# A change to a kernel

A Trainium2 kernel in raw Bass. Each change is traced through the code before it is run; then its result is given, and at the end why.

## The inputs

The reference program's inputs, by name, type and shape:

~~~text
L0_attn_a_hidden_states: float32 [8, 256, 256]
L0_attn_a_wq: float32 [256, 256]
L0_attn_a_wk: float32 [256, 256]
L0_attn_a_wv: float32 [256, 256]
L0_attn_a_wo: float32 [256, 256]
L0_attn_a_bern_u: float32 [1, 16]
L0_attn_b_wq: float32 [256, 3072]
L0_attn_b_wkv_a: float32 [256, 128]
L0_attn_b_wkv_b: float32 [64, 4096]
L0_attn_b_wo: float32 [2048, 256]
L0_attn_b_kv_norm_scale: float32 [64]
L0_ffn_W_gate: float32 [16, 256]
L0_ffn_W_qkv: float32 [768, 256]
~~~

## The kernel

This version passes the check below. Parts that the changes do not touch are left out, as marked.

~~~python
import itertools
from contextlib import ExitStack
import concourse.bass as bass
from concourse import mybir
B, T, D, H = 8, 256, 256, 16
P = 128
NT = T // P
NC = D // P
HD = D // H
NOPE, ROPE, VD, LORA = 128, 64, 128, 64
QH = NOPE + ROPE
SB, RB = T // 10, T // 2
E_TOK = T - RB
KA = SB + RB
KA_PAD = RB + 32
# ... lines 16 to 35 stand in the diff
C_SINB = C_COSB + NT * ROPE
C_END = C_SINB + NT * ROPE
C_ALL = C_END + 2 * T
F_V, F_K, F_G = D, 2 * D, 3 * D
F_COLS = 3 * D + H
# ... lines 41 to 52 left out
def hybrid_layers_kernel(nc, x_in, a_wT, a_woT, a_u, f_wT, b_wqn, b_wqp, b_wkT, b_wvT, b_wo, b_wkva,
# ... lines 54 to 57 left out
    AX = mybir.AxisListType
    ds = bass.ds
    ctx = ExitStack()
    with ctx:
        def sb(name, shape, dt=f32, stack=ctx):
            return stack.enter_context(nc.sbuf_tensor(name, shape, dt))
        def sem(name):
            return ctx.enter_context(nc.semaphore(name))
        x_all = sb("x_all", [P, B * NT * D])
        cst = sb("cst", [P, C_END])
        cst16 = sb("cst16", [H, D + P + 1])
        ident_bf = sb("ident_bf", [P, P], bf16)
        mask_bf = sb("mask_bf", [P, P], bf16)
        big_pos = sb("big_pos", [P, 1])
        big_neg = sb("big_neg", [P, 1])
        expo = sb("expo", [P, NT])
# ... lines 74 to 80 left out
        x_lo = sb("x_lo", [P, NC, TX], f32r)
        f_hi = sb("f_hi", [P, NC, F_COLS], f32r)
# ... lines 83 to 90 stand in the diff
        inv_sum = sb("inv_sum", [P, 4, NT])
        weights = sb("weights", [P, 12 * 3 * P])
# ... lines 93 to 99 stand in the diff
        arena = sb("arena", [P, ARENA])
        ident = cst[:, C_ID:C_ID + P]
        probs = weights[:, 0:4 * 3 * P].rearrange("p (h k) -> p h k", h=4)
        probsT = weights[:, 4 * 3 * P:].rearrange("p (h q) -> p h q", h=8)
        ps = [ctx.enter_context(nc.psum_tensor(f"bank{i}", [P, 512], f32)) for i in range(8)]
        ps_s, ps_t, ps_o, ps_a, ps_b = ps[0:3], ps[3:5], ps[5], ps[6], ps[7]
        p1, p2, ps_r = ps[0:2], ps[2:4], ps[4]
        s_const, s_rope = sem("constants_loaded"), sem("rotation_tables_loaded")
        s_x0, s_x = sem("first_x_loaded"), sem("x_loaded")
        s_wk, s_wq, s_wv = sem("a_keys_loaded"), sem("a_queries_loaded"), sem("a_values_loaded")
        s_wf, s_id = sem("f_loaded"), sem("identity_loaded")
        s_w = sem("small_weights_loaded")
        s_fill, s_shift = sem("stack_fills_done"), sem("shift_rows_filled")
        s_dfill = sem("dve_fills_done")
        s_arena = sem("arena_initialised")
        s_split, s_fsplit = sem("a_weights_split"), sem("f_weights_split")
        s_low, s_expo = sem("a_weights_low"), sem("exponent_filled")
# ... lines 117 to 129 stand in the diff
                      gate=11, gate_exp=1, s_ps=STEPS, maxed=STEPS, sT_ps=STEPS, exp=STEPS, causal=STEPS)]
        sf.append({**sf[0], "past": B})
        sm = signals("attn_b", "b", kva_ps=1, kva=3, rms=2, k_tok=2, k_odd=1, kT_ps=1, kT=1, qa_ps=4, qa_out=4, qr_ps=4,
                     qr_dve=4, qr_out=4, q_got=128, normed=2 * H, wo_ps=H // 2, scores=H, maxed=H,
                     exp=H, pT_ps=H, copied=H, oT=H // 2, o_ps=H // 2)
        def at(s, name, b, n):
            per = s["per"][name]
            return s[name], b * per + ((s["past"] + 1) * per + n)
        def wait_apart(eng, signal, value):
            eng.wait_ge(signal, value)
        def wait_since(eng, s, name, b, n):
            signal, value = at(s, name, b, n)
            if value > 0:
                eng.wait_ge(signal, value)
# ... lines 144 to 147 left out
        def halves(p):
            return p[:, :].rearrange("p (t d) -> p t d", t=2)
        scope_a, scope_b, scope_c = ExitStack(), ExitStack(), ExitStack()
# ... lines 151 to 157 stand in the diff
        rep_lo = sb("rep_lo", [P, NC, P], f32r, scope_a)
        scope_a.close()
# ... lines 160 to 170 left out
        def cut(*shapes):
            lo, views = 0, []
# ... lines 173 to 191 left out
        def room(lo):
            _, nm, nm_row, lg, g_s, g_d, g_e, g_eq, g_hot, g_hotv, g_pick, kv_sh, pT_more = cut(
# ... lines 194 to 197 left out
        sa.update(nm=nm, nm_row=nm_row)
# ... lines 199 to 203 left out
        rope2 = q_lo[:, :, :].bitcast(f32)
        h_pos = rope1
        def pe_staged(c, x):
            return st_pe[:, c, W_ABS:].rearrange("p (h x f) -> p h x f", x=2, f=ROPE // 2)[:, :, x, :]\
# ... lines 208 to 218 stand in the diff
        def mm3(out_ap, lhs, rhs, stop=True):
            (lh, ll), (rh, rl) = lhs, rhs
            steps = [(l, r, c) for c in range(NC) for l, r in ((lh, rh), (lh, rl), (ll, rh))]
            for i, (l, r, c) in enumerate(steps):
# ... lines 223 to 268 left out
        def act_shift_hi(s, b, o):
# ... lines 270 to 272 left out
            act.activation(s["nm_row"][0:2 * OCT, 0, o, :].bitcast(f32r), nm_bank(s, b, o), ACT.Copy)\
                .then_inc(s["nm_hi"], 1)
        def dve_shift_lo(s, b, o):
            v = nc.vector
            v.wait_ge(*at(s, "nm_hi", b, o + 1))
            nm_row = s["nm_row"]
            v.tensor_tensor(nm_row[0:2 * OCT, 1, o, :].bitcast(f32r), nm_bank(s, b, o), nm_row[0:2 * OCT, 0, o, :],
                            ALU.subtract).then_inc(s["nm_lo"], 1)
        def sp_put_shift(s, b, o):
# ... lines 282 to 309 stand in the diff
            act.wait_ge(*at(s, "r_ps", b, o))
            act.activation(oT[:, :, :].rearrange("p i q -> p (i q)"), ps_o[:, :], ACT.Copy).then_inc(s["oT"], 1)
        def pe_turn_out(s, b, o):
            for i in range(4):
                last = nc.tensor.transpose(ps_r[:, i * P:(i + 1) * P], oT[:, i // 2, i % 2 * P:(i % 2 + 1) * P], ident)
            last.then_inc(s["r_ps"], 1)
        def dve_quotients(s, b, o):
# ... lines 317 to 323 left out
            for g in range(2):
                lo = (o * OCT + g * G) * HD
# ... lines 326 to 345 left out
        def steps_beside_b(h):
            return [(n // STEPS - 2, n % STEPS) for n in range(3 * h // 2, 3 * (h + 1) // 2)]
        def spread_bank(b):
            return (ps_b if b < B - 1 else ps_o)[:, 0:D]
        def there(b):
# ... lines 351 to 364 stand in the diff
                    eng.sem_inc(s[name], n)
        blk = ctx.enter_context(nc.Block())
        @blk.sync
        def _(sp):
# ... lines 369 to 371 left out
            sp.dma_start(cst[:, 0:C_COS], consts[:, 0:C_COS]).then_inc(s_id, 16)
            sp.dma_start(st_a[:, :, A_K:A_V], a_cols[:, :, 2 * D:3 * D]).then_inc(s_wk, 16)
            sp.dma_start(st_a[:, :, 0:A_K], a_cols[:, :, 0:D]).then_inc(s_wq, 16)
            sp.dma_start(cst[:, C_COS:C_COSB], consts[:, C_COS:C_COSB]).then_inc(s_rope, 16)
            sp.dma_start(st_a[:, :, A_V:A_COLS], a_cols[:, :, 4 * D:5 * D]).then_inc(s_wv, 16)
            sp.dma_start(cst16[:, 0:D + P], consts16).then_inc(s_const, 16)
            sp.dma_start(cst16[:, D + P:D + P + 1], a_u).then_inc(s_const, 16)
            sp.dma_start(cst[:, C_COSB:C_END], consts[:, C_COSB:C_END]).then_inc(s_const, 16)
# ... lines 380 to 382 left out
            sp.dma_start(wo_a[:, :, :], a_woT.rearrange("(c p) n -> p c n", p=P)).then_inc(s_w, 16)
            sp.dma_start(st_f, f_cols).then_inc(s_wf, 16)
            sp.dma_start(norm_bc[:, :], b_norm.partition_broadcast(P)).then_inc(s_w, 16)
# ... lines 386 to 402 stand in the diff
                def store(b):
                    sp.wait_ge(*at(s, "x_done", b, 1))
# ... lines 405 to 416 stand in the diff
                        store(b - 2)
# ... lines 418 to 432 left out
            def place_rotated(b):
                sp.wait_ge(*at(sm, "qr_out", b, 4))
                wait_since(sp, sm, "scores", b - 2, H)
                for j in range(4):
                    for x in range(2):
                        row = (1 - j % 2) * LORA + x * (ROPE // 2)
# ... lines 439 to 441 left out
            for s, b, k in steps_af():
# ... lines 443 to 448 left out
                if s is not sa and (b, k) == (B - 1, 11):
                    sp.wait_ge(b_lo, 6)
                    sp.dma_start(rope_b, consts[:, C_END:C_ALL].rearrange("p (n t) -> p n t", n=2)).then_inc(b_rope, 16)
# ... lines 452 to 457 left out
            sp.wait_ge(s_out, 16 * B)
        @blk.gpsimd
        def _(pool):
# ... lines 461 to 469 stand in the diff
            y_flat = y[:, :, :].rearrange("p t d -> p (t d)")
            zero = g.to_reg(0.0)
            def rotated(b, n):
                r1, r2, f = (rot1, rot2, q_f) if n == "q" else (krot1, krot2, k_f)
                n_t, table = (T, C_SIN) if n == "q" else (KA_PAD, C_SINK)
# ... lines 475 to 480 left out
                pool.wait_ge(*at(sa, "q_last" if n == "q" else "e_ps", b, 0))
                g.tensor_tensor(f, r1, r2, ALU.add).then_inc(sa[n + "_f"], 1)
            def last_query(b):
                pool.wait_ge(*at(sa, "q_f", b, 1))
                pool.wait_ge(*at(sa, "e_ps", b, 0))
                for c in range(NC):
                    g.tensor_scalar(q_bd[:, c, :], cst[:, C_HM + c * H:C_HM + (c + 1) * H],
                                    q_f[:, c, T - 1:T], None, ALU.mult).then_inc(sa["q_last"], 1)
# ... lines 489 to 496 stand in the diff
                g.tensor_tensor(x_lo[:, :, :], hT, x_hi[:, :, :].bitcast(f32), ALU.subtract).then_inc(sa["x_lo"], 1)
            def guard(b, o, j):
                pool.wait_ge(*at(sa, "exp", b, o * ITEMS + (j + 2 if j else 1)))
# ... lines 500 to 509 stand in the diff
                    low(b + 1, "k")
# ... lines 511 to 528 left out
            def ffn(s):
                def keys_of_f(b):
# ... lines 531 to 541 stand in the diff
                    pool.wait_ge(*at(s, "exp", b, k + 1))
                    g.affine_select(part, part, [[0, n], [1, P]], ALU.is_ge, zero, base=0, channel_multiplier=-1)\
# ... lines 544 to 590 left out
            for b in range(B + 2):
                for k in range(STEPS):
                    step_g(b, k)
        @blk.scalar
# ... lines 595 to 609 stand in the diff
            act.wait_ge(s_wq, 16)
            split_turned(a_hi, st_a, 0, s_split)
            def exp_a(b, o, i):
                n = o * ITEMS + i
                act.wait_ge(*at(sa, "sT_ps", b, n + 1))
                wait_since(act, sa, "o_ps", b - 1, o + 1)
                into = psT[:, o, :] if i == FIRST_KEYS else pT[o * G + i - (i > FIRST_KEYS)]
                a.activation(into, p2[n % 2][:, :], ACT.Exp, scale=-1.0).then_inc(sa["exp"], 1)
            def high(b, n):
# ... lines 619 to 626 stand in the diff
                act.wait_ge(*at(sa, n + "_rot1", b, 1))
                for into, of in ((slice(0, P // 2), slice(P // 2, P)), (slice(P // 2, P), slice(0, P // 2))):
                    last = a.activation(r[into], halves(bank)[of, :, 0:n_t], ACT.Copy)
                last.then_inc(sa[n + "_swap"], 1)
            def small_values(b):
                wait_since(act, sa, "o_ps", b - 3, 2)
                blocks = v_blk[:, b % 3].rearrange("p g (j c) -> p g j c", j=G)
                for j in range(G):
                    rows = slice(j * VC, j * VC + SB)
                    last = a.activation(blocks[rows, :, j, 0:HD],
# ... lines 637 to 648 stand in the diff
                if k == 2 and there(b + 1):
# ... lines 650 to 652 left out
                if (b, k) == (2, 3):
                    act.wait_ge(s_wf, 16)
                    split_turned(f_hi, st_f, 0, s_fsplit)
                    a.activation(f_hi[:, :, D:F_COLS], st_f[:, :, D:F_COLS], ACT.Copy).then_inc(s_fsplit, 1)
# ... lines 657 to 699 left out
            def ffn(s):
                def exp(b, k):
                    act.wait_ge(*at(s, "sT_ps", b, k + 1))
                    if b == 0:
                        act.wait_ge(*(at(sa, "o_ps", B - 1, 1 + (k >= G)) if s is sf[0] else at(sm, "o_ps", B - 1, H // 2)))
                    wait_since(act, s, "o_ps", b - 1, k // 6 + 1)
                    a.activation(s["pT"][(STEPS * b + k) % N_PT], p2[k % 2][:, :], ACT.Exp).then_inc(s["exp"], 1)
                def step(b, k):
                    if s is sf[0] and (b, k) == (-1, 0):
# ... lines 709 to 719 stand in the diff
                    if k == 4 and there(b - 2):
# ... lines 721 to 729 left out
                        act_x_hi(s, b + 2)
# ... lines 731 to 737 stand in the diff
                return step
            def weights_b(k):
                if k in (1, 2):
                    if k == 1:
                        act.wait_ge(s_stage, 16 * N_STAGED)
                    if k == 1:
                        a.activation(wb_hi[:, :, 0:W_ABS], st_pe[:, :, 0:W_ABS], ACT.Copy).then_inc(b_hi, 1)
# ... lines 745 to 811 left out
        def _(dve):
# ... lines 813 to 819 left out
            def fill_values():
                dve.wait_ge(s_arena, 6)
                for i in range(3):
                    v.memset(v_big[:, i, :, HD:HD + 1], 1.0).then_inc(s_arena, 1)
                    blocks = v_blk[:, i].rearrange("p g (j c) -> p g j c", j=G)
                    for j in range(G):
                        v.memset(blocks[j * VC:j * VC + SB, :, j, HD:HD + 1], 1.0).then_inc(s_arena, 1)
                dve.wait_ge(s_arena, N_ARENA)
# ... lines 828 to 835 stand in the diff
                dve.wait_ge(s_dfill, N_DVE_FILLS - 3)
                for m in v_sh:
# ... lines 838 to 846 stand in the diff
                split_turned(a_lo, st_a, a_hi, n, s_low)
            def split_values():
                dve.wait_ge(s_split, 3)
                v.tensor_tensor(a_lo[:, :, A_V:A_COLS], st_a[:, :, A_V:A_COLS], a_hi[:, :, A_V:A_COLS].bitcast(f32),
                                ALU.subtract).then_inc(s_low, 1)
# ... lines 852 to 872 left out
            def guard_first(b, o):
                dve.wait_ge(*at(sa, "exp", b, o * ITEMS + FIRST_KEYS + 1))
                v.tensor_scalar(psT[:, o, :], psT[:, o, :], 0.0, None, ALU.max).then_inc(sa["guard_first"], 1)
            def maximum_a(b, k):
# ... lines 877 to 885 stand in the diff
                v.tensor_scalar(nm[:, o, :], nm[:, o, :], CLAMP, -CLAMP, ALU.min, ALU.max).then_inc(sa["clamped"], 1)
            def rotate(b, n):
                n_t, r, bank, table = (T, rot1, ps_b, C_COS) if n == "q" else (KA_PAD, krot1, ps_a, C_COSK)
                dve.wait_ge(*at(sa, n + "_ps", b, 1))
                dve.wait_ge(*at(sa, n + "_f", b, 0))
                v.tensor_tensor(r, halves(bank)[:, :, 0:n_t],
                                cst[:, table:table + n_t].unsqueeze(1).to_broadcast([P, NC, n_t]),
                                ALU.mult).then_inc(sa[n + "_rot1"], 1)
            def rotated_first(n):
                r1, r2, f = (rot1, rot2, q_f) if n == "q" else (krot1, krot2, k_f)
                n_t, table = (T, C_SIN) if n == "q" else (KA_PAD, C_SINK)
# ... lines 897 to 901 left out
            def low_first(n):
                f, hi, lo = (q_f, q_hi, q_lo) if n == "q" else (k_f, k_hi, k_lo)
# ... lines 904 to 945 left out
            def add_to_values(b):
                dve.wait_ge(*at(sa, "b_ps", b, 1))
                dve.wait_ge(*at(sa, "v_big", b, 1))
                into = v_big[:, b % 3, :, 0:HD]
                v.tensor_tensor(into, into, spread_bank(b).rearrange("p (h d) -> p h d", h=H),
                                ALU.add).then_inc(sa["v_done"], 1)
            def step_a(b, k):
# ... lines 953 to 1018 left out
                if there(b):
                    maximum_a(b, k)
                    if k % OCT == OCT - 1:
                        clamp(b, k // OCT)
# ... lines 1023 to 1037 stand in the diff
                                           bank.rearrange("p (h d) -> p h d", h=H),
                                           hot[:, t, :].unsqueeze(2).to_broadcast([P, H, HD]), ALU.mult)
                def prepare_f(b, k):
# ... lines 1041 to 1043 left out
                    elif k == 4:
                        dve.wait_ge(*at(s, "q_hi", b, 1))
# ... lines 1046 to 1131 left out
            def rotary(dst, src, cos, sin, heads_dim):
                hr = ROPE // 2
                shape = [P, heads_dim, ROPE]
# ... lines 1135 to 1175 left out
            def maxima_b(b, h):
                dve.wait_ge(*at(sm, "scores", b, h + 1))
                dve.wait_ge(*at(sm, "pT_ps", b, h - 3))
                for t in range(NT):
                    part = slice(t * P, t * P + (t + 1) * P)
# ... lines 1181 to 1228 left out
        def _(pe):
            mm, transpose = nc.tensor.matmul, nc.tensor.transpose
# ... lines 1231 to 1244 stand in the diff
                    pe.wait_ge(*at(sa, f"shift{o}", b, 32))
                pe.wait_ge(*at(sa, "exp", b, n - 1))
                for g in range(2):
# ... lines 1248 to 1255 stand in the diff
                                  skip_group_check=True)
                last.then_inc(sa["sT_ps"], 1)
            def turn_maxima_a(b, o):
# ... lines 1259 to 1262 left out
                transpose(nm_bank(sa, b, o), nm[:, o, :], ident).then_inc(sa["nm_ps"], 1)
# ... lines 1264 to 1307 left out
            def project_a(b, n, c):
# ... lines 1309 to 1314 left out
                lo, n_t = (T - RB, KA_PAD) if n == "k" else (0, T)
# ... lines 1316 to 1346 left out
            def step_a(b, k):
# ... lines 1348 to 1351 left out
                    pe.wait_ge(s_low, 2)
                if (b, k) == (-1, 7):
# ... lines 1354 to 1361 stand in the diff
                    scores_aT(b - 1, k // OCT, ITEM_STEPS[k % OCT])
                if k == 15 and there(b + 2) and b != -1 or (b, k) == (0, 0):
# ... lines 1364 to 1395 left out
                    attend_a(b - 1, 0)
                if k == 14 and there(b - 1):
# ... lines 1398 to 1415 stand in the diff
                    if k % 6 == 0:
# ... lines 1417 to 1423 stand in the diff
                    if s is sf[0] and b == 0:
                        pe.wait_ge(*(at(sa, "y", B - 1, 3) if o else at(sa, "oT", B - 2, 2)))
                    elif s is sf[0] and (b, o) == (1, 0):
# ... lines 1427 to 1429 left out
                    transpose(nm_bank(s, b, o), s["nm"][:, o, :], ident).then_inc(s["nm_ps"], 1)
                def attend_f(b, o, part):
# ... lines 1432 to 1437 left out
                    for j in range(G):
                        rows = ps_o[j * VC:(j + 1) * VC, :]
# ... lines 1440 to 1468 left out
                def prepare_f(b, k):
# ... lines 1470 to 1473 left out
                    elif k == 8:
                        pe.wait_ge(*at(s, "k_sel", b, 1))
                        for t in range(NT):
                            last = mm3(halves(ps_a)[:, t, :], cols(X, t * P, P), cols(FW, F_V, D))
# ... lines 1478 to 1485 stand in the diff
                        pe.wait_ge(s_fsplit, 4)
                        pe.wait_ge(s_dfill, N_DVE_FILLS)
                    if s is sf[0] and (b, k) == (0, 0):
                        pe.wait_ge(*at(sa, "maxed", B - 1, H))
                    if s is sf[0] and (b, k) == (1, 0):
                        pe.wait_ge(*at(sa, "exp", B - 1, 2 * ITEMS))
# ... lines 1492 to 1549 left out
            def attend_b(b, p):
                pe.wait_ge(*at(sm, "copied", b, 2 * p + 2))
                pe.wait_ge(*at(sm, "oT", b, p))
                for k, (lo, n) in enumerate(((0, T), (T, P))):
                    for j in range(2):
                        last = mm(halves(ps_o)[j * LORA:(j + 1) * LORA, p % 2, T - n:T], kv_tok[b % 2][:, k, 0:LORA],
                                  probsT[:, (2 * p + j) % 8, lo:lo + n], start=k == 0, stop=k == 1,
                                  skip_group_check=True)
# ... lines 1558 to 1650 left out
def constants():
    import numpy as np
    f = np.float32
# ... lines 1654 to 1659 stand in the diff
    ang = np.repeat(np.concatenate([ang, ang]), P // HD, 0).astype(f)
    sign = np.repeat(np.array([-1, 1], f), P // 2)[:, None]
    k_scale = f(-(HD ** -0.5))
    keys = np.concatenate([np.arange(T - RB, T), np.arange(KA_PAD - RB)])
    for lo, table in ((C_COS, np.cos(ang)), (C_SIN, np.sin(ang) * sign),
                      (C_COSK, np.cos(ang[:, keys]) * k_scale), (C_SINK, np.sin(ang[:, keys]) * sign * k_scale)):
# ... lines 1666 to 1672 stand in the diff
    cos, sin = np.cos(ang), np.sin(ang)
# ... lines 1674 to 1718 left out
~~~

## The check

Each version is built for the chip and then run in the instruction-level simulator with its race detector on. The run must end, and the outputs must be finite and agree with the reference within bounds. A version can fail by a data race, a semaphore race, a deadlock, NaN or inf, wrong values, a read of memory that it has not written, or a refusal by the build. The simulator fills memory that was never written with NaN and refuses most reads of bytes that still belong to an earlier tile. The race detector takes semaphore waits and drains, with what follows from them, as order. Queue order serves between TensorE's matmuls and transposes, except in the row-tile case below; on another engine it does not order a compute instruction's write after an earlier compute instruction's read, whatever the distance. It also counts as data races, when nothing orders them, two engines on one PSUM bank and 32-partition quadrant, reads included; two matmuls from different row tiles of one tiling mode into one bank and quadrant; and two Pool instructions in which different Q7 cores both read or both write the same 16 partitions, the cores being counted from each operand's start partition. A wait on an engine's compute instruction covers its earlier compute instructions. Most reads of SBUF or PSUM bytes last written under another tensor's name are refused, padding included.

## Change 1, to the kernel above

~~~diff
--- before.py
+++ after.py
@@ -16,20 +16,21 @@
 KA_EVEN = KA + KA % 2
 G = 4
 VC = 32
-STK, STK_F = 96, 98
+STK, STK_F, N_STK = 96, 100, 3
 STEPS, OCT, N_PT = 12, 8, 12
 ITEMS, FIRST_KEYS = 5, 1
 ITEM_STEPS = {0: 0, 2: 1, 3: 2, 5: 3, 6: 4}
 ARENA = 12544
-N_DVE_FILLS, N_STAGED = 14, 25
+N_DVE_FILLS, N_STAGED = 12, 25
 N_ARENA = 21
 CLAMP = 3.0e38
 FLT_MAX = 3.4028234663852886e38
 BIG = 1.0e4
 EPS_LN, EPS_RMS = 1e-5, 1e-6
 SCALE_B = QH ** -0.5
-C_ID, C_MASK = 0, P
-C_COS, C_SIN, C_COSK, C_SINK = 2 * P, 2 * P + T, 2 * P + 2 * T, 2 * P + 2 * T + KA_PAD
+C_ID, C_MASK, C_SIGN = 0, P, 2 * P
+C_COS = C_SIGN + NC
+C_SIN, C_COSK, C_SINK = C_COS + T, C_COS + 2 * T, C_COS + 2 * T + KA_PAD
 C_HM = C_SINK + KA_PAD
 C_DESC = C_HM + NC * H
 C_COSB = C_DESC + H
@@ -83,8 +84,8 @@
         f_lo = sb("f_lo", [P, NC, F_COLS], f32r)
         q_hi = sb("q_hi", [P, NC, T], f32r)
         q_lo = sb("q_lo", [P, NC, T], f32r)
-        q_stack = [sb(f"q_stack{i}", [STK_F, H, T], f32r) for i in range(2)]
-        kf_stack = [sb(f"kf_stack{i}", [STK_F, T], f32r) for i in range(3)]
+        q_stack = [sb(f"q_stack{i}", [STK_F, OCT, T], f32r) for i in range(N_STK)]
+        kf_stack = [sb(f"kf_stack{i}", [STK_F, NC, T], f32r) for i in range(3)]
         v_sh = [sb(f"v_sh{i}", [P, NT, VC]) for i in range(3)]
         neg_max = sb("neg_max", [P, 4, NT])
         sums = sb("sums", [P, 4, NT])
@@ -93,7 +94,7 @@
         oT = sb("oT", [P, 2, T])
         recip = sb("recip", [P, 2, NT, G])
         y = sb("y", [P, NT, D])
-        k48 = sb("k48", [P, NT, 3 * HD], f32r)
+        k48 = sb("k48", [P, NT, 9 * HD], f32r)
         norm_bc = sb("norm_bc", [P, LORA])
         sq_sum = sb("sq_sum", [P, NT])
         rms = sb("rms", [P, NT])
@@ -117,13 +118,13 @@
         s_stage = sem("attn_b_weights_staged")
         s_out = sem("out_stored")
         b_rope, b_prep, b_hi, b_lo, b_mvo, b_mask = sem("b_rope"), sem("b_prep"), sem("b_hi"), sem("b_lo"), sem("b_mvo"), sem("b_mask")
-        TURNED = dict(q_hi=1, q_lo=1, q_got0=48, q_got1=48, nm_ps=2, nm_hi=2, nm_lo=2, shift0=32, shift1=32,
+        TURNED = dict(q_hi=1, q_lo=1, q_got=96, nm_ps=2, nm_hi=2, nm_lo=2, shift0=32, shift1=32,
                       o_ps=2, oT=2, r_ps=2, y=6)
         def signals(layer, kind, **own):
             per = dict(stats=4, rstd=2, xn=1, xT=1, x_hi=1, x_lo=1, x_done=1, **own)
             return dict(kind=kind, per=per, past=0, **{n: sem(f"{layer}_{n}") for n in per})
         sa = signals("attn_a", "a", **TURNED, hT=3, q_ps=1, q_swap=1, q_rot1=1, q_rot2=1, q_f=1, k_ps=1, k_swap=1,
-                     k_rot1=1, k_rot2=1, k_f=1, k_hi=1, k_lo=1, k_got0=48, k_got1=48, q_last=2, tok_ps=1, e_tok=1, e_ps=1,
+                     k_rot1=1, k_rot2=1, k_f=1, k_hi=1, k_lo=1, k_got=96, q_last=2, tok_ps=1, e_tok=1, e_ps=1,
                      e_dve=11, e_exp=3, v_ps=1, v_big=1, v_small=1, b_ps=1, v_done=1, rep=2, s_ps=H, maxed=H,
                      clamped=2, sT_ps=2 * ITEMS, exp=2 * ITEMS, guard=8, guard_first=2, yT_ps=1, yT=1, wo_ps=NT, guarded=5)
         sf = [signals("ffn", "f", **TURNED, q_ps=1, kg_ps=2, k_sel=3, k48=3, kT_ps=1, k_stack=1, v_ps=1, v_sel=2,
@@ -151,7 +152,7 @@
         a_hi = sb("a_hi", [P, NC, A_COLS], f32r, scope_a)
         a_lo = sb("a_lo", [P, NC, A_COLS], f32r, scope_a)
         wo_a = sb("wo_a", [P, NC, D], f32, scope_a)
-        ka_stack = [sb(f"ka_stack{i}", [STK_F, H, KA_PAD], f32r, scope_a) for i in range(2)]
+        ka_stack = [sb(f"ka_stack{i}", [STK_F, NC, OCT, KA_PAD], f32r, scope_a) for i in range(N_STK)]
         k_hi = sb("k_hi", [P, NC, KA_PAD], f32r, scope_a)
         k_lo = sb("k_lo", [P, NC, KA_PAD], f32r, scope_a)
         rep_hi = sb("rep_hi", [P, NC, P], f32r, scope_a)
@@ -208,11 +209,16 @@
                 .rearrange("p (g j) f -> p g j f", j=4)
         def pe_columns(w, c, x):
             return w[:, c, W_PE:W_COLS].rearrange("p (g x j f) -> p x g j f", x=2, j=4, f=ROPE // 2)[:, x]
-        def by_head(w, c, n):
+        def by_head(w, c, n, g):
             v = w[:, c, n * D:(n + 1) * D]
-            return v.rearrange("p (g j d) -> p g d j", g=NC, d=HD)
-        def by_feature(w, c, n):
-            return w[:, c, n * D:(n + 1) * D].rearrange("p (g d j) -> p g d j", g=NC, d=HD)
+            if w is st_f:
+                return v.rearrange("p (s g r d) -> p g d s r", g=NC, r=2, d=HD)[:, g]
+            return v.rearrange("p (o g j d) -> p g d o j", g=NC, j=G, d=HD)[:, g]
+        def by_feature(w, c, n, g):
+            v = w[:, c, n * D + g * P:n * D + (g + 1) * P]
+            return v.rearrange("p (d s r) -> p d s r", d=HD, r=2 if w is f_hi or w is f_lo else G)
+        def q_stack_of(s, b):
+            return q_stack[(b + (0 if s is sa else B if s is sf[0] else 2 * B)) % N_STK]
         X, AW, FW, WB = (x_hi, x_lo), (a_hi, a_lo), (f_hi, f_lo), (wb_hi, wb_lo)
         def cols(pair, lo, n):
             return tuple((lambda c, w=w: w[:, c, lo:lo + n]) for w in pair)
@@ -282,28 +288,33 @@
             sp = nc.sync
             for i, name in enumerate(("nm_hi", "nm_lo")):
                 sp.wait_ge(*at(s, name, b, o + 1))
-                row = STK + i
-                sp.dma_start(q_stack[b % 2][row:row + 1, o * OCT:(o + 1) * OCT, :].bitcast(f32)
-                             .rearrange("o h q -> o (h q)"),
+                row = STK + i * NC
+                sp.dma_start(q_stack_of(s, b)[row:row + NC, o * G:(o + 1) * G, :].bitcast(f32)
+                             .rearrange("g j q -> g (j q)"),
                              s["nm_row"][0:2 * OCT, i, o, :]).then_inc(s[f"shift{o}"], 16)
-        def sp_stack_f(s, b, o):
+        def sp_stack_f(s, b):
             sp = nc.sync
             sp.wait_ge(*at(s, "q_lo", b, 1))
-            if s is sf[0] and b < 2:
-                sp.wait_ge(*at(sa, "sT_ps", B - 2 + b, (o + 1) * ITEMS))
+            if s is sf[0] and b < N_STK:
+                sp.wait_ge(*at(sa, "sT_ps", B - N_STK + b, 2 * ITEMS))
             else:
-                wait_since(sp, s, "sT_ps", b - 2, (o + 1) * STEPS // 2)
-            for row, part in enumerate((q_hi, q_hi, q_lo)):
-                sp.dma_start(q_stack[b % 2][row * HD:(row + 1) * HD, o * OCT:(o + 1) * OCT, :].bitcast(f32),
-                             part[:, o, :].bitcast(f32)).then_inc(s[f"q_got{o}"], 16)
-        def sp_stack(b, n, o):
+                wait_since(sp, s, "sT_ps", b - N_STK, STEPS)
+            for g in range(NC):
+                for i, part in enumerate((q_hi, q_hi, q_lo)):
+                    row = (3 * g + i) * HD
+                    sp.dma_start(q_stack_of(s, b)[row:row + HD, :, :].bitcast(f32),
+                                 part[:, g, :].bitcast(f32)).then_inc(s["q_got"], 16)
+        def sp_stack(b, n):
             sp = nc.sync
             sp.wait_ge(*at(sa, n + "_lo", b, 1))
-            wait_since(sp, sa, "sT_ps", b - 2, (o + 1) * ITEMS)
-            stack, n_t, rows = (q_stack, T, (q_hi, q_hi, q_lo)) if n == "q" else (ka_stack, KA, (k_hi, k_lo, k_hi))
-            for row, part in enumerate(rows):
-                sp.dma_start(stack[b % 2][row * HD:(row + 1) * HD, o * OCT:(o + 1) * OCT, 0:n_t].bitcast(f32),
-                             part[:, o, 0:n_t].bitcast(f32)).then_inc(sa[f"{n}_got{o}"], 16)
+            wait_since(sp, sa, "sT_ps", b - N_STK, 2 * ITEMS)
+            for g in range(NC):
+                for i, part in enumerate((q_hi, q_hi, q_lo) if n == "q" else (k_hi, k_lo, k_hi)):
+                    row = (3 * g + i) * HD
+                    into = q_stack[b % N_STK][row:row + HD, :, :] if n == "q" else \
+                        ka_stack[b % N_STK][row:row + HD, g, :, 0:KA]
+                    sp.dma_start(into.bitcast(f32), part[:, g, 0:T if n == "q" else KA].bitcast(f32))\
+                        .then_inc(sa[n + "_got"], 16)
         def act_out_T(s, b, o):
             act = nc.scalar
             act.wait_ge(*at(s, "o_ps", b, o + 1))
@@ -351,14 +362,14 @@
             return 0 <= b < B
         def bank_heads(k):
             oct_, quad, part = k // 6, k % 6 // 3, k % 3
-            h = oct_ * OCT + quad * 4
-            return (h, 4, 0) if part == 0 else (h + 2 * (part - 1), 2, 1)
+            slot = oct_ * G + quad * 2
+            return (slot, 2, 0) if part == 0 else (slot + part - 1, 1, 1)
         def item_heads(stack, k):
             o, i = divmod(k, 6)
-            heads = stack[:, o * OCT:(o + 1) * OCT, :]
+            slots = stack[:, o * G:(o + 1) * G, :].rearrange("p (g r) q -> p g r q", g=2)
             if i < 4:
-                return heads.rearrange("p (g j) q -> p g j q", g=2)[:, :, i, :]
-            return heads.rearrange("p (g i j) q -> p j g i q", g=2, i=2)[:, :, :, i - 4, P:T]
+                return i // 2, slots[:, :, i % 2, :]
+            return i - 4, slots.rearrange("p g r q -> p r g q")[:, :, :, P:T]
         def begin(eng, s, lo=0, step=1):
             for name, n in list(s["per"].items())[lo::step]:
                 if n:
@@ -386,17 +397,14 @@
             begin(sp, sf[0])
             begin(sp, sm)
             def step_a(b, k):
-                if (b, k) in ((-1, 8), (0, 8)):
-                    sp.wait_ge(s_fill, 2 if b < 0 else 8)
-                if k == 0 and there(b):
-                    sp_stack(b, "q", 1)
-                    sp_stack(b, "k", 1)
+                if k == 8 and -1 <= b < N_STK - 1:
+                    sp.wait_ge(s_fill, NC * (b + 2))
                 if k == 3 and there(b - 1):
                     sp_put_shift(sa, b - 1, 1)
                 if k == 8 and there(b + 1):
-                    sp_stack(b + 1, "k", 0)
+                    sp_stack(b + 1, "k")
                 if k == 10 and there(b + 1):
-                    sp_stack(b + 1, "q", 0)
+                    sp_stack(b + 1, "q")
                 if k == 12 and there(b):
                     sp_put_shift(sa, b, 0)
             def ffn(s, last_layer):
@@ -405,12 +413,10 @@
                     sp.dma_start(out[ds(b, 1)].rearrange("o (t p) d -> p (o t) d", p=P),
                                  x_batch(b).rearrange("p (t d) -> p t d", t=NT)).then_inc(s_out, 16)
                 def step(b, k):
-                    if k == 0 and there(b):
-                        sp_stack_f(s, b, 1)
                     if k == 2 and there(b - 1):
                         sp_put_shift(s, b - 1, 1)
                     if k == 5 and there(b + 1):
-                        sp_stack_f(s, b + 1, 0)
+                        sp_stack_f(s, b + 1)
                     if k == 8 and there(b):
                         sp_put_shift(s, b, 0)
                     if k == 11 and last_layer and there(b - 2):
@@ -461,9 +467,7 @@
             g = nc.gpsimd
             g.memset(expo[:, :], -0.5).then_inc(s_expo, 1)
             pool.wait_ge(s_expo, 1)
-            for stack in ka_stack:
-                g.memset(stack[STK:STK_F, :, :].bitcast(f32), -1.0).then_inc(s_shift, 1)
-            pool.wait_ge(s_shift, 2)
+            g.memset(k48[:, :, :].bitcast(f32), 0.0).then_inc(s_dfill, 1)
             def residual(s, b, src, ready):
                 pool.wait_ge(*ready)
                 g.tensor_tensor(x_batch(b), x_batch(b), src, ALU.add).then_inc(s["x_done"], 1)
@@ -489,8 +493,7 @@
             def low(b, n):
                 f, hi, lo = (q_f, q_hi, q_lo) if n == "q" else (k_f, k_hi, k_lo)
                 pool.wait_ge(*at(sa, n + "_hi", b, 1))
-                for o in range(2):
-                    pool.wait_ge(*at(sa, f"{n}_got{o}", b, 0))
+                pool.wait_ge(*at(sa, n + "_got", b, 0))
                 g.tensor_tensor(lo[:, :, :], f, hi[:, :, :].bitcast(f32), ALU.subtract).then_inc(sa[n + "_lo"], 1)
             def x_lo_a(b):
                 pool.wait_ge(*at(sa, "x_hi", b, 1))
@@ -500,10 +503,11 @@
                 p = pT[o * G + j]
                 g.tensor_scalar(p, p, 0.0, None, ALU.max).then_inc(sa["guard"], 1)
             def step_a(b, k):
-                if (b, k) == (-2, 6):
-                    for stack in ka_stack:
-                        g.memset(stack[STK:STK_F, :, KA:KA_PAD].bitcast(f32), 0.0).then_inc(s_shift, 1)
-                    pool.wait_ge(s_shift, 4)
+                if k == 12 and -1 <= b < N_STK - 1:
+                    pool.wait_ge(s_fill, NC * (b + 2))
+                    pool.wait_ge(*at(sa, "q_last", b + 1, NC))
+                    g.memset(ka_stack[b + 1][STK:STK_F, :, :, KA:KA_PAD].bitcast(f32), 0.0).then_inc(s_shift, 1)
+                    pool.wait_ge(s_shift, b + 2)
                 if k == 4 and b >= 0 and there(b + 1):
                     rotated(b + 1, "k")
                 if k == 6 and b >= 0 and there(b + 1):
@@ -531,11 +535,11 @@
                     kv_sh = s["gate_room"][-1]
                     pool.wait_ge(*at(s, "k_sel", b, 3))
                     pool.wait_ge(*at(s, "kT_ps", b, 0))
-                    g.tensor_copy(k48[:, :, 0:HD], kv_sh).then_inc(s["k48"], 1)
+                    hi, lo, again = (k48[:, :, i * HD:(i + 1) * HD] for i in range(3, 6))
+                    g.tensor_copy(hi, kv_sh).then_inc(s["k48"], 1)
                     pool.wait_ge(*at(s, "k48", b, 1))
-                    g.tensor_tensor(k48[:, :, HD:2 * HD], kv_sh, k48[:, :, 0:HD].bitcast(f32),
-                                    ALU.subtract).then_inc(s["k48"], 1)
-                    g.tensor_copy(k48[:, :, 2 * HD:3 * HD], k48[:, :, 0:HD].bitcast(f32)).then_inc(s["k48"], 1)
+                    g.tensor_tensor(lo, kv_sh, hi.bitcast(f32), ALU.subtract).then_inc(s["k48"], 1)
+                    g.tensor_copy(again, hi.bitcast(f32)).then_inc(s["k48"], 1)
                 def causal(b, k):
                     n = 2 if k % 6 < 4 else 4
                     part = s["pT"][(STEPS * b + k) % N_PT].rearrange("p (h q) -> p h q", h=n)[:, :, 0:P]
@@ -595,15 +599,16 @@
         def _(act):
             a = nc.scalar
             begin(act, sa, 1, 2)
-            def fill(stack, lo=0, n=H):
-                rows = stack[0:STK, lo:lo + n, :]
-                a.activation(rows, expo[0:STK, 0:1].unsqueeze(2).to_broadcast(list(rows.shape)), ACT.Copy,
-                             scale=0.0).then_inc(s_fill, 1)
-            act.wait_ge(s_expo, 1)
-            fill(q_stack[0])
+            def fill(stack, g):
+                rows = stack[:, g, :, :]
+                a.activation(rows, cst[0:STK_F, C_SIGN + g:C_SIGN + g + 1].unsqueeze(2).to_broadcast(list(rows.shape)),
+                             ACT.Copy).then_inc(s_fill, 1)
+            act.wait_ge(s_id, 16)
+            for g in range(NC):
+                fill(ka_stack[0], g)
             def split_turned(hi, staged, n, signal):
-                for c in range(NC):
-                    last = a.activation(by_feature(hi, c, n), by_head(staged, c, n), ACT.Copy)
+                for c, g in itertools.product(range(NC), range(NC)):
+                    last = a.activation(by_feature(hi, c, n, g), by_head(staged, c, n, g), ACT.Copy)
                 last.then_inc(signal, 1)
             act.wait_ge(s_wk, 16)
             split_turned(a_hi, st_a, 1, s_split)
@@ -619,8 +624,7 @@
                 f, hi = (q_f, q_hi) if n == "q" else (k_f, k_hi)
                 act.wait_ge(*at(sa, n + "_f", b, 1))
                 act.wait_ge(*at(sa, n + "_lo", b, 0))
-                for o in range(2):
-                    act.wait_ge(*at(sa, f"{n}_got{o}", b, 0))
+                act.wait_ge(*at(sa, n + "_got", b, 0))
                 a.activation(hi[:, :, :], f, ACT.Copy).then_inc(sa[n + "_hi"], 1)
             def swap(b, n):
                 n_t, r, bank = (T, rot2, ps_b) if n == "q" else (KA_PAD, krot2, ps_a)
@@ -637,12 +641,8 @@
                                         ps_a[rows, 0:D].rearrange("p (g j d) -> p g j d", g=G, j=G)[:, :, j, :], ACT.Copy)
                 last.then_inc(sa["v_small"], 1)
             def step_a(b, k):
-                if (b, k) == (-1, 0):
-                    fill(ka_stack[0])
-                if (b, k) in ((-1, 10), (-1, 12), (-1, 14), (0, 0)):
-                    fill(q_stack[1], 4 * ((k - 10) // 2 if b < 0 else 3), 4)
-                if (b, k) in ((0, 2), (0, 4)):
-                    fill(ka_stack[1], 4 * (k - 2), 8)
+                if k in (2, 4) and 0 <= b < N_STK - 1:
+                    fill(ka_stack[b + 1], k // 2 - 1)
                 if (b, k) == (-1, 3):
                     act.wait_ge(s_wv, 16)
                     a.activation(a_hi[:, :, A_V:A_COLS], st_a[:, :, A_V:A_COLS], ACT.Copy).then_inc(s_split, 1)
@@ -709,11 +709,8 @@
                         act.wait_ge(s_dfill, N_DVE_FILLS)
                     if k == 3 and there(b + 1):
                         act.wait_ge(*at(s, "q_ps", b + 1, 1))
-                        for o in range(2):
-                            act.wait_ge(*at(s, f"q_got{o}", b + 1, 0))
-                        if s is sf[0] and b + 1 == 0:
-                            for o in range(2):
-                                act.wait_ge(*at(sa, f"q_got{o}", B - 1, 48))
+                        act.wait_ge(*(at(sa, "q_got", B - 1, 96) if s is sf[0] and b + 1 == 0 else
+                                      at(s, "q_got", b + 1, 0)))
                         a.activation(q_hi[:, :, :], halves(ps_b), ACT.Copy).then_inc(s["q_hi"], 1)
                     if k == 3 and there(b - 1):
                         act_shift_hi(s, b - 1, 1)
@@ -731,7 +728,7 @@
                     if k == 11 and there(b + 1):
                         act.wait_ge(*at(s, "kT_ps", b + 1, 1))
                         wait_since(act, s, "sT_ps", b - 2, STEPS)
-                        a.activation(kf_stack[(b + 1) % 3][0:3 * HD, :], ps_b[0:3 * HD, 0:T],
+                        a.activation(kf_stack[(b + 1) % 3][0:STK, :, :], halves(ps_b)[0:STK, :, :],
                                      ACT.Copy, scale=HD ** -0.5).then_inc(s["k_stack"], 1)
                     if there(b - 1):
                         exp(b - 1, k)
@@ -828,8 +825,9 @@
             def fill_for_f(i):
                 if i < 3:
                     v.memset(v_sh[i][:, :, :], 0.0).then_inc(s_dfill, 1)
-                    v.memset(kf_stack[i][0:STK, :].bitcast(f32), 0.0).then_inc(s_dfill, 1)
-                    v.memset(kf_stack[i][STK:STK_F, :].bitcast(f32), 1.0).then_inc(s_dfill, 1)
+                    v.tensor_scalar(kf_stack[i][STK:STK_F, :, :],
+                                    cst[STK:STK_F, C_SIGN:C_SIGN + NC].unsqueeze(2).to_broadcast([STK_F - STK, NC, T]),
+                                    -1.0, None, ALU.mult).then_inc(s_dfill, 1)
                     return
                 v.tensor_copy(ident_bf[:, :], ident).then_inc(s_dfill, 1)
                 v.tensor_copy(mask_bf[:, :], cst[:, C_MASK:C_MASK + P]).then_inc(s_dfill, 1)
@@ -838,9 +836,9 @@
                     v.memset(m[:, :, HD:HD + 1], 1.0).then_inc(s_dfill, 1)
                 dve.wait_ge(s_dfill, N_DVE_FILLS)
             def split_turned(lo, staged, hi, n, signal):
-                for c in range(NC):
-                    last = v.tensor_tensor(by_feature(lo, c, n), by_head(staged, c, n),
-                                           by_feature(hi, c, n).bitcast(f32), ALU.subtract)
+                for c, g in itertools.product(range(NC), range(NC)):
+                    last = v.tensor_tensor(by_feature(lo, c, n, g), by_head(staged, c, n, g),
+                                           by_feature(hi, c, n, g).bitcast(f32), ALU.subtract)
                 last.then_inc(signal, 1)
             def split_a(n):
                 dve.wait_ge(s_split, 2 - n)
@@ -877,9 +875,8 @@
                 dve.wait_ge(*at(sa, "s_ps", b, k + 1))
                 if k % OCT == 0:
                     wait_since(dve, sa, "nm_ps", b - 1, k // OCT + 1)
-                i = k % OCT * NT
-                v.tensor_reduce(nm[:, k // OCT, i:i + NT],
-                                p1[k % 2][:, 0:NT * KA_PAD].rearrange("p (t k) -> p t k", t=NT)[:, :, 0:KA], AX.X,
+                into = nm[:, k // OCT, :].rearrange("p (g i) -> p g i", g=NC)[:, :, k % OCT]
+                v.tensor_reduce(into, p1[k % 2][:, 0:NT * KA_PAD].rearrange("p (t k) -> p t k", t=NT)[:, :, 0:KA], AX.X,
                                 ALU.min).then_inc(sa["maxed"], 1)
             def clamp(b, o):
                 dve.wait_ge(*at(sa, "maxed", b, (o + 1) * OCT))
@@ -1023,15 +1020,15 @@
             def ffn(s):
                 lg, g_s, g_d, g_e, g_eq, g_hot, g_hotv, g_pick, kv_sh = s["gate_room"]
                 def maximum(b, k):
-                    h, n, t = bank_heads(k)
+                    slot, n, t = bank_heads(k)
                     dve.wait_ge(*at(s, "s_ps", b, k + 1))
                     if k % 6 == 0:
                         if s is sf[0] and b == 0:
                             dve.wait_ge(*at(sa, "nm_ps", B - 1, k // 6 + 1))
                         else:
                             wait_since(dve, s, "nm_ps", b - 1, k // 6 + 1)
-                    into = s["nm"][:, k // 6, :].rearrange("p (h t) -> p h t", t=NT)[:, h % OCT:h % OCT + n, t]
-                    v.tensor_reduce(into, p1[k % 2][:, :].rearrange("p (h k) -> p h k", h=n), AX.X, ALU.max,
+                    into = s["nm"][:, k // 6, :].rearrange("p (g s t) -> p s g t", g=NC, t=NT)[:, slot % G:slot % G + n, :, t]
+                    v.tensor_reduce(into, p1[k % 2][:, :].rearrange("p (s g k) -> p s g k", s=n, g=NC), AX.X, ALU.max,
                                     negate=True).then_inc(s["maxed"], 1)
                 def pick(t, bank, hot):
                     return v.tensor_tensor(g_pick[:, t, :].rearrange("p (h d) -> p h d", h=H),
@@ -1231,14 +1228,14 @@
             begin(pe, sa, 0, 2)
             pe.wait_ge(s_id, 16)
             def scores_a(b, k):
-                if k % OCT == 0:
-                    pe.wait_ge(*at(sa, f"q_got{k // OCT}", b, 48))
-                    pe.wait_ge(*at(sa, f"k_got{k // OCT}", b, 48))
+                if k == 0:
+                    pe.wait_ge(*at(sa, "q_got", b, 96))
+                    pe.wait_ge(*at(sa, "k_got", b, 96))
                 pe.wait_ge(*at(sa, "maxed", b, k - 1))
-                for t in range(NT):
-                    last = mm(p1[k % 2][:, t * KA_PAD:t * KA_PAD + KA_EVEN], q_stack[b % 2][0:STK, k, t * P:(t + 1) * P],
-                              ka_stack[b % 2][0:STK, k, 0:KA_EVEN], start=True, stop=True)
-                last.then_inc(sa["s_ps"], 1)
+                slot, t = divmod(k, NT)
+                mm(p1[k % 2][:, 0:NC * KA_PAD].rearrange("p (g k) -> p g k", g=NC)[:, :, 0:KA_EVEN],
+                   q_stack[b % N_STK][0:STK, slot, t * P:(t + 1) * P], ka_stack[b % N_STK][0:STK, :, slot, 0:KA_EVEN],
+                   start=True, stop=True).then_inc(sa["s_ps"], 1)
             def scores_aT(b, o, i):
                 n = o * ITEMS + i
                 if i == 0:
@@ -1248,8 +1245,7 @@
                     for j in range(G) if i == FIRST_KEYS else (i - (i > FIRST_KEYS),):
                         rows, keys = (slice(j * VC, (j + 1) * VC), slice(RB, KA_PAD)) if i == FIRST_KEYS else \
                             (slice(0, P), slice(0, RB))
-                        h = o * OCT + g * G + j
-                        k_of, q_of = ka_stack[b % 2][:, h, keys], q_stack[b % 2][:, h, :]
+                        k_of, q_of = ka_stack[b % N_STK][:, g, o * G + j, keys], q_stack[b % N_STK][:, o * G + j, :]
                         if i == FIRST_KEYS:
                             k_of, q_of = k_of.bitcast(f32), q_of.bitcast(f32)
                         last = mm(p2[n % 2][rows, g * T:(g + 1) * T], k_of, q_of, start=True, stop=True,
@@ -1354,8 +1350,8 @@
                     pe.wait_ge(s_low, 3)
                 if (b, k) == (-1, 13):
                     pe.wait_ge(s_const, 48)
-                if (b, k) == (1, 0):
-                    pe.wait_ge(s_shift, 4)
+                if k == 0 and 1 <= b <= N_STK:
+                    pe.wait_ge(s_shift, b)
                 if there(b):
                     scores_a(b, k)
                 if k % OCT in ITEM_STEPS and there(b - 1):
@@ -1398,18 +1394,18 @@
                     attend_small(b - 1, 0)
             def ffn(s):
                 def scores_f(b, k):
-                    h, n, t = bank_heads(k)
+                    slot, n, t = bank_heads(k)
                     if k == 0:
                         pe.wait_ge(*at(s, "k_stack", b, 1))
-                    if k % 6 == 0:
-                        pe.wait_ge(*at(s, f"q_got{k // 6}", b, 48))
+                        pe.wait_ge(*at(s, "q_got", b, 96))
                     pe.wait_ge(*at(s, "maxed", b, k - 1))
-                    o = p1[k % 2][:, :].rearrange("p (h k) -> p h k", h=n)
-                    mm(o[:, :, t * P:(t + 1) * P], ident_bf[:, :], mask_bf[:, :].unsqueeze(1).to_broadcast([P, n, P]),
-                       start=True, stop=False, skip_group_check=True)
+                    o = p1[k % 2][:, :].rearrange("p (h k) -> p h k", h=n * NC)
+                    mm(o[:, :, t * P:(t + 1) * P], ident_bf[:, :],
+                       mask_bf[:, :].unsqueeze(1).to_broadcast([P, n * NC, P]), start=True, stop=False,
+                       skip_group_check=True)
                     for i in range(n):
-                        last = mm(o[:, i, :], q_stack[b % 2][0:STK, h + i, t * P:(t + 1) * P],
-                                  kf_stack[b % 3][0:STK, 0:(t + 1) * P], start=False, stop=i == n - 1,
+                        last = mm(o[:, i * NC:(i + 1) * NC, :], q_stack_of(s, b)[0:STK, slot + i, t * P:(t + 1) * P],
+                                  kf_stack[b % 3][0:STK, :, 0:(t + 1) * P], start=False, stop=i == n - 1,
                                   skip_group_check=True)
                     last.then_inc(s["s_ps"], 1)
                 def scores_T(b, k):
@@ -1417,7 +1413,8 @@
                         pe.wait_ge(*at(s, f"shift{k // 6}", b, 32))
                     pe.wait_ge(*at(s, "exp", b, k - 1))
                     kb = 0 if k % 6 < 4 else 1
-                    mm(p2[k % 2][:, :], kf_stack[b % 3][:, kb * P:(kb + 1) * P], item_heads(q_stack[b % 2], k),
+                    g, heads = item_heads(q_stack_of(s, b), k)
+                    mm(p2[k % 2][:, :], kf_stack[b % 3][:, g, kb * P:(kb + 1) * P], heads,
                        start=True, stop=True).then_inc(s["sT_ps"], 1)
                 def turn_maxima(b, o):
                     pe.wait_ge(*at(s, "maxed", b, 6 * o + 6))
@@ -1478,8 +1475,11 @@
                         last.then_inc(s["v_ps"], 1)
                     elif k == 10:
                         pe.wait_ge(*at(s, "k48", b, 3))
-                        for t in range(NT):
-                            last = transpose(ps_b[0:3 * HD, t * P:(t + 1) * P], k48[:, t, :].bitcast(f32), ident)
+                        for g in range(NC):
+                            part = slice((1 - g) * 3 * HD, (3 - g) * 3 * HD)
+                            for t in range(NT):
+                                last = transpose(halves(ps_b)[0:STK, g, t * P:(t + 1) * P], k48[:, t, part].bitcast(f32),
+                                                 ident)
                         last.then_inc(s["kT_ps"], 1)
                 def step(b, k):
                     if s is sf[0] and (b, k) == (-1, 0):
@@ -1654,6 +1654,8 @@
     c = np.zeros((P, C_ALL), f)
     c[:, C_ID:C_ID + P] = np.eye(P, dtype=f)
     c[:, C_MASK:C_MASK + P] = np.where(np.arange(P)[None, :] > np.arange(P)[:, None], f(-1e30), f(0))
+    for p in range(STK, STK_F):
+        c[p, C_SIGN + p % NC] = -1
     pos = np.arange(T, dtype=f)
     inv = (f(1.0) / f(10000.0) ** (np.arange(0, HD, 2, dtype=f) / f(HD))).astype(f)
     ang = pos[None, :] * inv[:, None]
@@ -1666,7 +1668,7 @@
         c[:, lo:lo + table.shape[1]] = table
     for t in range(NC):
         for p in range(P):
-            c[p, C_HM + t * H + t * OCT + p % OCT] = 1
+            c[p, C_HM + t * H + p % OCT // G * OCT + t * G + p % G] = 1
     c[:, C_DESC:C_DESC + H] = H - np.arange(H, dtype=f)
     inv = (f(1.0) / f(10000.0) ** (np.arange(0, ROPE, 2, dtype=f) / f(ROPE))).astype(f)
     ang = (pos[:, None] * inv[None, :]).astype(f).reshape(NT, P, ROPE // 2).transpose(1, 0, 2)
~~~

### Trace

1. Hunks in order.
- Constants: STK_F 98→100, N_STK=3, N_DVE_FILLS 14→12, C_SIGN adds 2 columns to cst.
- q_stack becomes 3×[100,8,256], kf_stack 3×[100,2,256], k48 [128,2,144], ka_stack 3×[100,2,8,160].
- q_got and k_got become one semaphore each, 96 per batch.
- by_head and by_feature take g; q_stack_of picks slot (b+0, 8 or 16)%3.
- sp_put_shift writes rows 96:98 and 98:100; sp_stack and sp_stack_f issue 6 DMAs and wait at distance N_STK.
- bank_heads and item_heads count slots.
- SP s_fill waits change; the k==0 stack calls go.
- Pool: the -1 memsets of ka_stack go, a k48 zero memset on s_dfill comes; padding memsets move to k==12; keys_of_f writes k48 columns 48:96.
- ACT: fill writes whole ka_stack from cst signs; the q_stack fills go; q_got waits merge; the kf copy covers 96 rows.
- DVE: fill_for_f, split_turned, maximum_a, maximum.
- PE: scores_a, scores_aT, s_shift waits, scores_f, scores_T, k48 transposes.
- constants: signs and C_HM.

2. SBUF space, bytes per partition. q_stack: 2×16×256×4=32768 becomes 3×8×256×4=24576, change -8192. kf_stack: 3072 becomes 6144, +3072. k48: 384 becomes 1152, +768. ka_stack: 2×16×160×4=20480 becomes 3×2×8×160×4=30720, +10240. cst +8. Net +5896 while scope_a is open. The other allocations are left out, so the total cannot be formed.

3. s_dfill count. Old: 3×3 + 2 copies + 3 ones = 14. New DVE side: 3×2 + 2 + 3 = 11. The Pool adds 1 through `g.memset(k48...).then_inc(s_dfill, 1)`, giving 12 = N_DVE_FILLS. The final total agrees.

4. The intermediate wait. `dve.wait_ge(s_dfill, N_DVE_FILLS - 3)` now waits for 9. At that point DVE has issued 8 increments, and the three ones-memsets come after the wait. So 9 needs all 8 DVE increments plus the Pool one; no other subset reaches 9. The Pool memset follows only `pool.wait_ge(s_expo, 1)`, so it cannot block. Values 9 and 12 are each met by one set only.

5. s_fill. ACT fills ka_stack[0] twice at the start (1, 2), ka_stack[1] at (0,2),(0,4) (3, 4), ka_stack[2] at (1,2),(1,4) (5, 6). SP waits at k==8 for 2, 4, 6 with b=-1, 0, 1, just before `sp_stack(b + 1, "k")` into stacks 0, 1, 2. ACT's fills come at smaller k than the wait, so no cycle appears. All increments come from ACT in one queue.

6. Zero blocks of ka_stack. fill writes rows 0:100 for group g from `cst[0:STK_F, C_SIGN + g]`, which is 0 below row 96 and -1 at rows 96, 98 (g=0) or 97, 99 (g=1). `act.wait_ge(s_id, 16)` covers `cst[:, 0:C_COS]`, and C_COS=258 includes columns 256, 257. DMAs then write rows 0:48 for g=0 and 48:96 for g=1, columns 0:153. The other rows stay zero from the fill. q_stack rows 0:96 are fully written by six DMAs of 16 rows each, rows 96:100 by sp_put_shift for both octets, which replaces the removed q fills. Those fills carried only `act.wait_ge(s_expo, 1)` and the s_fill counts recounted in step 5.

7. Pool padding memset. At k==12, b=-1, 0, 1, it waits s_fill 2, 4, 6 and `q_last` of b+1, writes rows 96:100, columns 153:160 of stack b+1, then waits s_shift 1, 2, 3. PE waits `s_shift, b` at (1,0),(2,0),(3,0), before scores_aT of batches 0, 1, 2 read `keys = slice(RB, KA_PAD)`. Does scores_a clash with it? It reads `[0:STK]` only, disjoint from rows 96:100. Column 153 (KA_EVEN=154) comes from the fill, ordered through SP's s_fill wait, the DMA and k_got. The previous Pool instruction, last_query, is waited at value NC=2, so the cross-core rule is met. Where last_query is called is left out. The k48 memset follows the s_expo wait; its Pool successor is left out.

8. Stack reuse in layer a. `wait_since(sp, sa, "sT_ps", b - N_STK, 2 * ITEMS)`: for b=3 it needs all 10 items of batch 0, the last readers of slot 0. For b<3 the value is (b-2)×10+10 by `at`: b=0 gives -10, skipped; b=1 gives 0, skipped; b=2 gives 10, the offset `(past+1)*per` absorbing begin's increments. b=7 waits on batch 4, slot 1. PE finishes batch b-3 during step b-2, before SP's (b-1, 8).

9. Reuse across layers. sa batches 5, 6, 7 use slots 2, 0, 1. sf[0] batches 0, 1, 2 use (8,9,10)%3 = 2, 0, 1 and wait on sa `sT_ps` of B-3+b = 5, 6, 7: matching. sf[1] batch 0 uses 16%3=1 and waits batch -3 with past=8, which is sf[0] batch 5, slot 13%3=1. The slots line up.

10. got semaphores. Six DMAs × 16 = 96 per batch. A new set is issued only after `n_lo` of b, which follows `n_hi`, which waits `n_got` at (b,0), the full previous total. No partial value is waited on. PE waits 96 at k==0; SP issued both sets at (b-1, 8) and (b-1, 10).

11. DMA layouts. Stack: source 128 partitions × n against destination 16 rows × 8 slots × n, so partition d×8+slot; by_feature orders columns `(d s r)`, matching. Shift: source 16×128=2048, destination 2×4×256=2048, order (g, j, t, p). maximum_a writes column g×8 + k%8 with k%8 = j×2+t; it matches.

12. Head map of layer a. by_head `(o g j d)` gives head o×8+g×4+j at slot o×4+j. scores_aT reads `[:, g, o * G + j]`, the old h = o×8+g×4+j. C_HM: slot s=p%8 gives (s//4)×8+t×4+s%4, the same head. Hi row 96+g and lo row 98+g meet the -1 only in group g. scores_a writes [128,2,154] inside 320 columns of one bank.

13. Head map of layer f. by_head `(s g r d)` gives head s×4+g×2+r at slot 2s+r. Old item i<4 held heads o×8+{i, 4+i}. New: g=i//2, slots o×4+a×2+i%2, heads (2o+a)×4+(i//2)×2+i%2 = o×8+4a+i, equal. Old item i≥4 in order (j, g): o×8+4g+2(i-4)+j. New in order (r, a): o×8+4a+2(i-4)+r, equal.

14. scores_f. Part 0: n=2, o is [4,128]; each `q_stack` matmul writes [2,128]. Parts 1, 2: n=1, o is [2,256], mask on columns 128:256 with start=True, then start=False over 0:256. By the Trainium skill, PSUM page, first_mm clears the bank's bits, so unmasked columns overwrite and masked ones add. maximum writes `p s g t` slices [n,2] from [s,g,k]; shapes agree with step 11's order.

15. kf_stack. g=0 transposes k48 columns 48:144 (keys, then zeros); g=1 columns 0:96 (zeros, then keys). The zeros reach PE through `pe.wait_ge(s_dfill, N_DVE_FILLS)`. The ACT copy fills rows 0:96 after `kT_ps`. Rows 96:100 get +1 from -1×sign, input and output both starting at partition 96. DVE's order after s_id passes through s_split from ACT, which waited s_id first.

16. Weighing. No printed line gives a certain fault. Possible ones, ranked: the 5896-byte growth against an unseen total; a Pool neighbour of the new k48 memset; operand acceptance of the 3-D float32r outputs. The riskiest new access is the Pool memset into ka_stack rows 96:100, closed by `pool.wait_ge(s_fill, NC * (b + 2))` and `pe.wait_ge(s_shift, b)`. The forecast is a pass.

Verdict before the run: it passes the check (chance of passing: 62 in 100).

### Result

The version failed with a data race.

~~~text
RaceCondition: Serialization hazard (Pool instruction with Q7 core 6 writing SBUF partitions 96-111 then Pool instruction with Q7 core 0 writing SBUF partitions 96-111): the earlier instruction is Pool instruction #42 and engine Pool is only synchronized with Pool instructions through #41 when the current instruction issues; two Q7 cores both reading, or both writing, the same 16 SBUF partitions at the same time can corrupt data and hang the Pool engine (seen on trn2 hardware). Make the Pool engine wait for the earlier instruction's completion before it issues the current one.
Earlier instruction:
I-799 :  PL TensorScalarPtr wait:S[attn_a_exp]>=16 out=[dt.float32@weights_set+2048:[[4608, 128], [1, 512]]] in=[dt.float32@weights_set+2048:[[4608, 128], [1, 512]], 0] op0=AluOpType.max reverse0=False op1=AluOpType.bypass reverse1=False apply_transpose=False is_tensor_scalar_addr=False is_scalar_tensor_tensor=False is_tensor_tensor_scan=False negate_second_output=False  update:S[attn_a_guard]++1
Current instruction:
I-802 :  PL Memset wait:S[attn_a_q_last]>=8 out=[dt.float32@ka_stack2_set+245913:[[2560, 4], [160, 16], [1, 7]]] mode=Const constant=0  update:S[shift_rows_filled]++1
~~~

## Trying a fix

The message sets two Pool writes against each other. The earlier, #42, is `guard(0, 1, 0)`: its wait `attn_a_exp` >= 16 is 0×10 + 10 + 6. The current one is the padding memset at (1, 12): `attn_a_q_last` >= 8 is 2×2 + 2 + 2. The guard starts at partition 0, so core 6 writes 96-111; the memset starts at `STK` = 96, so core 0 writes them. Step 7 took `last_query` for the previous Pool instruction, but its wait reaches only #41. Change 1 put the memset at k==12, behind attention work of batch b-1. The repair must wait for the guard's completion: it is the fifth of its batch, four of octet 0 and one of octet 1, by the likely order of the left-out calls. At b=-1 and b=0 no guard precedes. The `pool.wait_ge(s_shift, b + 2)` already closes the side after the memset.

~~~diff
--- before.py
+++ after.py
@@ -507,4 +507,5 @@
                     pool.wait_ge(s_fill, NC * (b + 2))
                     pool.wait_ge(*at(sa, "q_last", b + 1, NC))
+                    wait_since(pool, sa, "guard", b - 1, G + 1)
                     g.memset(ka_stack[b + 1][STK:STK_F, :, :, KA:KA_PAD].bitcast(f32), 0.0).then_inc(s_shift, 1)
                     pool.wait_ge(s_shift, b + 2)
~~~

At b=1 the wait is for 0×8 + 8 + 5 = 13, reached by the guard already queued ahead, so it cannot block if that guard is the fifth. At b=0 it is 5, covered by the 8 that `begin` adds; at b=-1 it is -3 and skipped. No count or space changes. The remaining risk is a fault behind this one, since the run stopped early: the ffn layers, their head views and the shared stacks have not been seen to run. Chance of passing: 80 in 100.

The patched version passed the check.

The run confirms that waiting for `guard` of `b - 1` at `G + 1` satisfies the check and does not block; the patched version was not run on a chip. The try took the guard's place as fifth from calls that are left out. The patch cures the fault and keeps all of change 1. It gives up the overlap of that guard with the memset at b=1. The other hunks passed together; none was tested alone.

## Why change 1 failed

The rule comes from the check and the message: Q7 cores are counted from each operand's start partition, and two Pool instructions in which different cores both read or both write the same 16 partitions need a wait or an explicit drain between them. In the passing kernel the padding memset ran at `(b, k) == (-2, 6)`, before any `exp` that a guard could follow. The message reports corruption and hangs on trn2.

The trace in hindsight. Step 7 went wrong: "The previous Pool instruction, last_query, is waited at value NC=2, so the cross-core rule is met." It assumed that `last_query` directly precedes the memset, while its next sentence conceded that the call is left out. The question had to stay open.

The printed code gave the warning. At b=1, `scores_aT(b - 1, ...)` has already begun the second octet by k=8, and `guard` follows the `exp` of its items with a 128-partition Pool write. The new block had no wait on `sa["guard"]`, and no step visited `guard`.

Step 16 named the right access but closed it with `s_fill` and `s_shift`, which do not order it after this guard. The counts in steps 2 to 5 and 8 hold on recount. The 5896-byte growth, the k48 memset and the float32r matmul operands, which step 16 ranked as risks, remain in the patched version, and it passes.

To carry over. When a Pool instruction whose operand starts at a partition such as 96 moves into a steady-state loop, list every Pool instruction that can issue before it on each trip, including trips where later pipeline stages have started. Check that a wait or an explicit drain before it covers each of them in which a different core touches the same 16 partitions in the same way, both reading or both writing, and not only one named earlier instruction. Check the Pool instructions that follow it in the same way. One that shares no such partitions, or maps them to the same cores, needs no wait under this rule.
